# A change to a kernel

A Trainium2 kernel in raw Bass. Each change is traced through the code before it is run; then its result is given, and at the end why.

## The inputs

From the reference program:

~~~python
kernel_name = 'mk_conv_preact_d4_conv_nchw8_r4_adc212'
~~~

The reference program's inputs, by name, type and shape:

~~~text
x: float32 [2, 8, 256, 256]
L0_conv_w1: float32 [8, 256, 1024]
L0_conv_b1: float32 [8, 1024]
L0_conv_w2: float32 [8, 1024, 256]
L0_conv_b2: float32 [8, 256]
L1_conv_weight: float32 [8, 8, 3, 3]
L1_conv_bias: float32 [8]
L2_conv_w1: float32 [8, 256, 1024]
L2_conv_b1: float32 [8, 1024]
L2_conv_w2: float32 [8, 1024, 256]
L2_conv_b2: float32 [8, 256]
L3_conv_w1: float32 [8, 256, 1024]
L3_conv_b1: float32 [8, 1024]
L3_conv_w2: float32 [8, 1024, 256]
L3_conv_b2: float32 [8, 256]
~~~

## The kernel

This version passes the check below.

~~~python
from contextlib import ExitStack
import concourse.bass as bass
import concourse.mybir as mybir
F32 = mybir.dt.float32
F32R = mybir.dt.float32r
ALU = mybir.AluOpType
ACT = mybir.ActivationFunctionType
AX = mybir.AxisListType
B, C, N, D, H = 2, 8, 256, 256, 1024
PART = 128
DC = D // PART
NC = N // PART
TOK = B * N
HT = H // PART
NPAIR = C // 2
LAYERS = 3
EXPERTS = LAYERS * C
BCOLS = C * HT + C * DC
GN_EPS = 1e-5
RING = 4
KS = 3
ROWS = PART // C
OUTR = ROWS - (KS - 1)
NBLK = -(-D // OUTR)
LASTROW = D + 2 - ROWS
NP = N + 2
TILES = -(-NBLK // 2)
CRING = 3
DP = D + 2
BOTH = tuple(range(B))
CROSSED = (C - 2, C - 1, C, C + 1)
PASSES = ([(E, BOTH) for E in range(C - 2)]
          + [(E, (b,)) for pair in (CROSSED[0:2], CROSSED[2:4]) for b in range(B) for E in pair]
          + [(E, BOTH) for E in range(C + 2, EXPERTS)])
UNITS = HT * len(PASSES)
def pass_of(E, b):
    return next(p for p, (e, bs) in enumerate(PASSES) if e == E and b in bs)
def first_pass(E):
    return pass_of(E, 0)
def last_pass(E):
    return pass_of(E, B - 1)
def unit(p, t):
    return HT * p + t
def halved(p):
    return len(PASSES[p][1]) == 1
def width(p):
    return N * len(PASSES[p][1])
SPLITS = [(p, b) for p, (E, bs) in enumerate(PASSES) for b in bs]
def split_no(p, b):
    return SPLITS.index((p, b))
def evicted_by(p):
    return DC * (p + 1)
P6, P7, P8, P9, P10, P11, P12, P13 = (pass_of(E, b) for pair in (CROSSED[0:2], CROSSED[2:4])
                                      for b in range(B) for E in pair)
def split_steps():
    at = {}
    for p, b in SPLITS[2:]:
        if p in (P6, P7):
            at[unit(p - 1, 2)] = (p, b)
        elif p == P8:
            at[unit(P6, 5)] = (p, b)
        elif p == P9:
            at[unit(P7, 5)] = (p, b)
        elif p == P11:
            at[unit(P10, 4)] = (p, b)
        elif p == P13:
            at[unit(P12, 4)] = (p, b)
        elif p not in (P10, P12):
            at[unit(p - 1, 2 + 2 * b)] = (p, b)
    return at
def weight_steps():
    at = {}
    for E in range(1, EXPERTS):
        p = first_pass(E) - 1
        steps = [unit(p, t) for t in range(HT)]
        if E == C:
            steps = [unit(P9, t) for t in (4, 5, 6, 7)] + [unit(P10, t) for t in (0, 1, 2, 3)]
        elif E == C + 1:
            steps = [unit(P10, t) for t in (4, 5, 6, 7)] + [unit(P11, t) for t in (1, 3, 5, 7)]
        for k, u in enumerate(steps):
            at.setdefault(u, []).append((E, k))
    return at
SPLIT_AT = split_steps()
WEIGHTS_AT = weight_steps()
EARLY = 6
CONV_AT = {unit(P8, 7): (0,), unit(P9, 0): (1, 2, 3), unit(P9, 1): (4, 5), unit(P9, 3): (6, 7, 8), unit(P9, 4): (9,),
           unit(P10, 7): (10,), unit(P11, 0): (11, 12, 13), unit(P11, 1): (14, 15), unit(P11, 3): (16, 17, 18),
           unit(P11, 4): (19,)}
FIRST_TILES = {min(u for u in CONV_AT if CONV_AT[u][0] // TILES == b) - 1: b * TILES for b in range(B)}
def usual(p):
    return dict(sums=unit(p, 0), aggregate=unit(p, 1), mean=unit(p, 3), variance=unit(p, 5), eps=unit(p, 6),
                scale=unit(p, 7))
JOBS = [
    (0, BOTH, -1, {}),
    (2, BOTH, -1, dict(sums=4, aggregate=5, mean=7, variance=8, eps=8, scale=9)),
    (4, BOTH, -1, usual(2)),
    (0, BOTH, 0, usual(3)),
    (6, BOTH, -1, usual(4)),
    (2, BOTH, 0, usual(5)),
    (4, BOTH, 0, usual(P7)),
    (6, (0,), 0, dict(early=unit(P7, 6), sums=unit(P8, 2), aggregate=unit(P8, 2), mean=unit(P8, 3),
                      variance=unit(P8, 4), eps=unit(P8, 5), scale=unit(P8, 5))),
    (0, (0,), 0.5, dict(sums=unit(P9, 7), aggregate=unit(P9, 7), mean=unit(P9, 7), variance=unit(P9, 7),
                        eps=unit(P9, 7), scale=unit(P9, 7))),
    (6, (1,), 0, dict(early=unit(P10, 0), sums=unit(P10, 2), aggregate=unit(P10, 2), mean=unit(P10, 3),
                      variance=unit(P10, 4), eps=unit(P10, 5), scale=unit(P10, 5))),
    (0, (1,), 0.5, dict(sums=unit(P11, 7), aggregate=unit(P11, 7), mean=unit(P11, 7), variance=unit(P11, 7),
                        eps=unit(P11, 7), scale=unit(P11, 7))),
    (2, BOTH, 0.5, usual(P12)),
    (4, BOTH, 0.5, usual(pass_of(10, 0))),
    (6, BOTH, 0.5, usual(pass_of(12, 0))),
    (0, BOTH, 1, usual(pass_of(14, 0))),
    (2, BOTH, 1, usual(pass_of(16, 0))),
    (4, BOTH, 1, usual(pass_of(18, 0))),
    (6, BOTH, 1, usual(pass_of(20, 0))),
]
NJOBS = len(JOBS)
CONV_JOBS = {b: [J for J, (e, bs, of, _) in enumerate(JOBS) if of == 0 and b in bs] for b in range(B)}
LAST_CONV_JOB = {b: max(CONV_JOBS[b]) for b in range(B)}
def jobs_at(stage, u):
    return [J for J, job in enumerate(JOBS) if job[3].get(stage) == u]
def job_of(E, b):
    f, e = divmod(E, C)
    of = (-1, 0.5, 1)[f]
    return next(J for J, job in enumerate(JOBS) if job[2] == of and job[0] == e - e % 2 and b in job[1])
def weighed(J):
    return sum(len(job[1]) for job in JOBS[:J])
def rows_back(k):
    d, end = OUTR * k, min(OUTR * (k + 1), D)
    j = d - LASTROW + 1 if k == NBLK - 1 else 1
    parts = []
    while d < end:
        c = d // PART
        n = min(end, (c + 1) * PART) - d
        parts.append((j, n, c, d % PART))
        d, j = d + n, j + n
    return parts
PIECES_BACK = sum(len(rows_back(k)) for k in range(NBLK))
def blocks(q):
    b, i = divmod(q, TILES)
    return b, slice(2 * i, min(2 * i + 2, NBLK))
def tile_width(q):
    b, own = blocks(q)
    return own.stop - own.start
def build(nc, x, w1, b1, w2, b2, cw, cb, out):
    x1_dram = nc.dram_tensor("x1_scratch", (C, DP, TOK), F32, kind="Internal").ap()
    with ExitStack() as ctx:
        def sb(name, shape, dt=F32, where=ctx):
            return where.enter_context(nc.sbuf_tensor(name, shape, dt))
        def bank(name):
            return ctx.enter_context(nc.psum_tensor(name, [PART, 512], F32))
        def sem(name):
            return ctx.enter_context(nc.semaphore(name))
        XT = sb("XT", [PART, DC, B, C, N])
        W1raw = sb("W1raw", [PART, DC, H])
        W2raw = sb("W2raw", [PART, HT, D])
        W1h = sb("W1h", [PART, 2, DC, H], F32R)
        W1l = sb("W1l", [PART, 2, DC, H], F32R)
        W2h = sb("W2h", [PART, 2, HT, D], F32R)
        W2l = sb("W2l", [PART, 2, HT, D], F32R)
        Xh = sb("Xh", [PART, 2, DC, B, N], F32R)
        with ExitStack() as use:
            XN = sb("XN", [PART, 2, DC, B, N], F32, use)
        Xl = sb("Xl", [PART, 2, DC, B, N], F32R)
        ident = sb("ident", [PART, PART])
        ones_mean = sb("ones_mean", [PART, PART])
        half = sb("half", [PART, B])
        gelu_table = sb("gelu_table", [PART, B])
        bias_rows = sb("bias_rows", [BCOLS, LAYERS, PART])
        BT = sb("BT", [PART, LAYERS * BCOLS])
        BN = sb("BN", [PART, 2, B, 2, 6])
        MV = sb("MV", [PART, B, 2])
        MEAN = sb("MEAN", [PART, B])
        DM = sb("DM", [PART, B])
        Q = sb("Q", [PART, B])
        VE = sb("VE", [PART, B])
        RS = sb("RS", [PART, B])
        ST = sb("ST", [PART, NJOBS, 2 * B])
        CST = sb("CST", [PART, 2 * B])
        conv_rep = sb("conv_rep", [PART, C, KS * KS])
        conv_out = sb("conv_out", [PART, C * KS * KS])
        member = sb("member", [PART, NPAIR, 2, ROWS])
        group = sb("group", [PART, NPAIR])
        of_group = sb("of_group", [PART, NPAIR, 2])
        conv_bias = sb("conv_bias", [PART, 1])
        conv_mean = sb("conv_mean", [PART, 1])
        conv_abs = sb("conv_abs", [PART, C * KS * KS])
        conv_sum = sb("conv_sum", [PART, 1])
        conv_neg = sb("conv_neg", [PART, C, KS * KS])
        conv_sign = sb("conv_sign", [PART, C, KS * KS])
        diag = sb("diag", [PART, KS, C, ROWS])
        mask = sb("mask", [PART, KS, ROWS])
        band_tap = sb("band_tap", [PART, KS, ROWS, C])
        band_sum = sb("band_sum", [PART, ROWS, C])
        BAND = sb("BAND", [PART, KS, ROWS, C], F32R)
        with ExitStack() as use:
            CN = sb("CN", [PART, CRING, 2, NP], F32, use)
        Cl = sb("Cl", [PART, CRING, 2, NP], F32R)
        Ch = sb("Ch", [PART, CRING, 2, NP], F32R)
        with ExitStack() as use:
            NAT = sb("NAT", [PART, NPAIR, B, 2, NC, D], F32, use)
        with ExitStack() as use:
            XFIN = sb("XFIN", [PART, 2, DC, B, N], F32, use)
            OUTT = sb("OUTT", [PART, B, NC, D], F32, use)
        XC = sb("XC", [PART, B, NBLK, NP])
        with ExitStack() as use:
            HR = sb("HR", [PART, RING, TOK], F32, use)
        Hl = sb("Hl", [PART, RING, TOK], F32R)
        Hh = sb("Hh", [PART, RING, TOK], F32R)
        G1 = [bank(f"G1_{i}") for i in range(2)]
        ACC = [[bank(f"ACC_{i}_{m}") for m in range(DC)] for i in range(2)]
        STAT = bank("STAT")
        TR = bank("TR")
        ROT = [ACC[1][0], ACC[1][1], ACC[0][0], ACC[0][1]]
        x_first = [sem(f"x_first{i}") for i in range(2 * B)]
        x_in = [sem(f"x_in{g}") for g in range(1, NPAIR)]
        w1_in, w2_in, bias_in, conv_in = sem("w1_in"), sem("w2_in"), sem("bias_in"), sem("conv_in")
        consts, diag_zero = sem("consts"), sem("diag_zero")
        in_tr, in_evac_act, in_evac_dve = sem("in_tr"), sem("in_evac_act"), sem("in_evac_dve")
        bias_tr, bias_t = sem("bias_tr"), sem("bias_t")
        bn_done, mv_done, mean_mm, dm_done = sem("bn_done"), sem("mv_done"), sem("mean_mm"), sem("dm_done")
        q_done, var_mm, ve_done, rs_done, st_done = (sem("q_done"), sem("var_mm"), sem("ve_done"), sem("rs_done"),
                                                     sem("st_done"))
        whi, wlo = sem("whi"), sem("wlo")
        xn_done, xhi, xlo = sem("xn_done"), sem("xhi"), sem("xlo")
        g1_done, gelu_done, hhi, hlo, g2_done = (sem("g1_done"), sem("gelu_done"), sem("hhi"), sem("hlo"),
                                                 sem("g2_done"))
        evicted = sem("evicted")
        prep = sem("prep")
        x1_out, xc_in = sem("x1_out"), sem("xc_in")
        x1_last = [[sem(f"x1_last{e}{b}") for b in range(B)] for e in range(2)]
        xc_last = [sem(f"xc_last{b}") for b in range(B)]
        cst_done, pads = sem("cst_done"), sem("pads")
        cn_done, chi, clo, conv_mm, cbiased, cadded = (sem("cn_done"), sem("chi"), sem("clo"), sem("conv_mm"),
                                                       sem("cbiased"), sem("cadded"))
        x2_in = [sem(f"x2_in{b}") for b in range(B)]
        out_tr, out_evac = sem("out_tr"), sem("out_evac")
        out_st = [sem(f"out_st{b}") for b in range(B)]
        block = ctx.enter_context(nc.Block())
        def wait(eng, s, value):
            if value > 0:
                eng.wait_ge(s, value)
        def acc(p, m):
            return ACC[p % 2][m][:, 0:width(p)]
        def conv_bank(q):
            return (ACC[1 if q % TILES < EARLY else 0] + [TR])[q % TILES % CRING]
        def bank_of(i):
            return ROT[i] if i < 4 else ROT[i % 2] if i < 8 else TR
        def evacuated(i):
            return (in_evac_dve, i // 2 - 2) if i % 2 == 0 else (in_evac_act, i // 2 + 3)
        def same_slot(p):
            E, bs = PASSES[p]
            return [pass_of(E - 2, b) for b in bs] if E >= 2 else []
        @block.sync
        def _(sp):
            def load_x(g):
                for b in range(B):
                    sp.dma_start(NAT[:, g, b], x[b, 2 * g:2 * g + 2].rearrange("e (c p) d -> p e c d", p=PART)
                                 ).then_inc(x_in[g - 1], 16)
            def load_w1(E):
                f, e = divmod(E, C)
                wait(sp, wlo, 8 * E - 4)
                sp.dma_start(W1raw[:], w1[f][e].rearrange("(c p) h -> p c h", p=PART)).then_inc(w1_in, 16)
            def load_w2(E):
                f, e = divmod(E, C)
                wait(sp, wlo, 8 * E)
                sp.dma_start(W2raw[:], w2[f][e].rearrange("(t p) d -> p t d", p=PART)).then_inc(w2_in, 16)
            for i in range(2 * B):
                e, b = divmod(i, B)
                sp.dma_start(NAT[:, 0, b, e], x[b, e].rearrange("(c p) d -> p c d", p=PART)).then_inc(x_first[i], 16)
            load_w1(0)
            for f in range(LAYERS):
                sp.dma_start(bias_rows[0:C * HT, f, :], b1[f].rearrange("e (t p) -> (e t) p", p=PART)
                             ).then_inc(bias_in, 16)
                sp.dma_start(bias_rows[C * HT:BCOLS, f, :], b2[f].rearrange("e (c p) -> (e c) p", p=PART)
                             ).then_inc(bias_in, 16)
            load_w2(0)
            load_x(1)
            load_w1(1)
            for i in range(C):
                sp.dma_start(conv_rep[i:PART:C], cw[:, i].rearrange("o a b -> o (a b)").unsqueeze(0)
                             .broadcast_to([ROWS, C, KS * KS])).then_inc(conv_in, 16)
            sp.dma_start(conv_out[:], cw.rearrange("o i a b -> o (i a b)").unsqueeze(0)
                         .broadcast_to([ROWS, C, C * KS * KS])).then_inc(conv_in, 16)
            sp.dma_start(conv_bias[:], cb.unsqueeze(0).unsqueeze(2).broadcast_to([ROWS, C, 1])
                         ).then_inc(conv_in, 16)
            load_x(2)
            load_w2(1)
            load_x(3)
            def store_x1(e, bs, done):
                sp.wait_ge(evicted, evicted_by(pass_of(e, bs[-1])))
                cols = slice(bs[0] * N, (bs[-1] + 1) * N)
                rows = x1_dram[e, :, cols].rearrange("r (b n) -> r b n", n=N)
                for i, b in enumerate(bs):
                    sp.dma_start(rows[1:D + 1, i].rearrange("(c p) n -> p c n", p=PART), XT[:, :, b, e]
                                 ).then_inc(done, 16)
                sp.dma_start(rows[0:1], XT[0:1, 0, bs[0]:bs[-1] + 1, e]).then_inc(done, 16)
                sp.dma_start(rows[D + 1:DP], XT[PART - 1:PART, DC - 1, bs[0]:bs[-1] + 1, e]).then_inc(done, 16)
            def load_xc(e, bs, stored, value, done):
                if e == 0:
                    sp.wait_ge(in_tr, B * C)
                sp.wait_ge(stored, value)
                all_rows = slice(e, PART, C)
                written, further = slice(e, OUTR * C, C), slice(OUTR * C + e, PART, C)
                last = NBLK - 1
                for b in bs:
                    rows = x1_dram[e, :, b * N:(b + 1) * N]
                    sp.dma_start(XC[written, b, 0:last, 1:N + 1],
                                 rows[0:OUTR * last].rearrange("(k j) n -> j k n", j=OUTR)).then_inc(done, 16)
                    sp.dma_start(XC[further, b, 0:last - 1, 1:N + 1],
                                 rows[OUTR:OUTR * last].rearrange("(k j) n -> j k n", j=OUTR)[0:KS - 1]
                                 ).then_inc(done, 16)
                    sp.dma_start(XC[further, b, last - 1, 1:N + 1], rows[OUTR * last:OUTR * last + KS - 1]
                                 ).then_inc(done, 16)
                    sp.dma_start(XC[all_rows, b, last, 1:N + 1], rows[LASTROW:DP]).then_inc(done, 16)
            def give_back(q):
                b, own = blocks(q)
                sp.wait_ge(cadded, q + 1)
                for k in range(own.start, own.stop):
                    for j, n, c, p0 in rows_back(k):
                        sp.dma_start(XT[p0:p0 + n, c, b].rearrange("p o n -> p (o n)"),
                                     XC[j * C:(j + n) * C, b, k, 1:N + 1]).then_inc(x2_in[b], 16)
            for E in range(2, C + 1):
                if E >= 3:
                    store_x1(E - 3, BOTH, x1_out)
                load_w1(E)
                if E >= 3:
                    load_xc(E - 3, BOTH, x1_out, 64 * (E - 2), xc_in)
                load_w2(E)
            for e in (C - 2, C - 1):
                store_x1(e, (0,), x1_last[e - C + 2][0])
                load_xc(e, (0,), x1_last[e - C + 2][0], 48, xc_last[0])
            for q in range(TILES):
                give_back(q)
            store_x1(C - 2, (1,), x1_last[0][1])
            load_xc(C - 2, (1,), x1_last[0][1], 48, xc_last[1])
            load_w1(C + 1)
            store_x1(C - 1, (1,), x1_last[1][1])
            load_xc(C - 1, (1,), x1_last[1][1], 48, xc_last[1])
            load_w2(C + 1)
            for q in range(TILES, B * TILES):
                give_back(q)
            for E in range(C + 2, 2 * C):
                load_w1(E)
                load_w2(E)
            def store_out(e, b, n):
                sp.wait_ge(out_evac, 2 * n - 1 + b)
                sp.dma_start(out[b, e].rearrange("(c p) d -> p c d", p=PART), OUTT[:, b]).then_inc(out_st[b], 16)
            for e in range(C):
                load_w1(2 * C + e)
                if e >= 3:
                    store_out(e - 3, 0, e - 2)
                load_w2(2 * C + e)
                if e >= 3:
                    store_out(e - 3, 1, e - 2)
            for e in range(C - 3, C):
                for b in range(B):
                    store_out(e, b, e + 1)
            for b in range(B):
                sp.wait_ge(out_st[b], 16 * C)
        @block.gpsimd
        def _(pool):
            nc.gpsimd.memset(ident[:], 0.0).then_inc(diag_zero, 1)
            nc.gpsimd.memset(ones_mean[:], 1.0 / PART).then_inc(consts, 1)
            nc.gpsimd.memset(half[:], -0.5).then_inc(consts, 1)
            nc.gpsimd.memset(diag[:], 0.0).then_inc(diag_zero, 1)
            nc.gpsimd.memset(member[:], 0.0).then_inc(diag_zero, 1)
            pool.wait_ge(diag_zero, 1)
            nc.gpsimd.affine_select(out=ident[:], in_=ident[:], compare_op=ALU.not_equal, fill=1.0, base=0,
                                    pattern=[[-1, PART]], channel_multiplier=1).then_inc(consts, 1)
            pool.wait_ge(diag_zero, 3)
            for kw in range(KS):
                nc.gpsimd.affine_select(out=diag[:, kw], in_=diag[:, kw], compare_op=ALU.not_equal, fill=1.0,
                                        base=C * (1 - kw), pattern=[[-1, C], [-C, ROWS]], channel_multiplier=1
                                        ).then_inc(consts, 1)
            nc.gpsimd.affine_select(out=member[:], in_=member[:], compare_op=ALU.not_equal, fill=1.0, base=0,
                                    pattern=[[-2, NPAIR], [-1, 2], [-C, ROWS]], channel_multiplier=1
                                    ).then_inc(consts, 1)
            def rstd(J):
                bs = JOBS[J][1]
                own = slice(bs[0], bs[-1] + 1)
                pool.wait_ge(ve_done, J + 1)
                nc.gpsimd.tensor_tensor(RS[:, own], VE[:, own], half[:, own], ALU.pow).then_inc(rs_done, 1)
            def double_edges(b):
                pool.wait_ge(xc_in, 16 * 8 * (C - 2))
                pool.wait_ge(xc_last[b], 16 * 8)
                nc.gpsimd.tensor_copy(XC[:, b, :, 0:1], XC[:, b, :, 1:2]).then_inc(pads, 1)
                nc.gpsimd.tensor_copy(XC[:, b, :, NP - 1:NP], XC[:, b, :, N:N + 1]).then_inc(pads, 1)
                pool.wait_ge(pads, 2 + 2 * b)
            def normalise_tile(q):
                b, own = blocks(q)
                wait(pool, conv_mm, q - CRING + 1)
                nc.gpsimd.tensor_scalar(CN[:, q % CRING, 0:tile_width(q)], XC[:, b, own], CST[:, b:b + 1],
                                        CST[:, B + b:B + b + 1], ALU.mult, ALU.add).then_inc(cn_done, 1)
            for J in range(NJOBS):
                rstd(J)
                for b in range(B):
                    if J == LAST_CONV_JOB[b]:
                        double_edges(b)
                        pool.wait_ge(cst_done, 2 + 2 * b)
                        for q in range(b * TILES, (b + 1) * TILES):
                            normalise_tile(q)
        @block.scalar
        def _(act):
            def x_evac(i):
                e, b = divmod(i, B)
                act.wait_ge(in_tr, i + 1)
                if i < 4:
                    act.wait_ge(bn_done, i + 1)
                src = bank_of(i)
                nc.scalar.activation(XT[:, :, b, e], src[:].rearrange("p (c n) -> p c n", c=DC), ACT.Copy
                                     ).then_inc(in_evac_act, 1)
            def w_hi(E, k):
                par, free = E % 2, HT * (last_pass(E - 2) + 1) if E >= 2 else 0
                if k < 4:
                    act.wait_ge(w1_in, 16 * (E + 1))
                    wait(act, g1_done, free)
                    c, hh = divmod(k, 2)
                    at = slice(hh * 512, hh * 512 + 512)
                    dst, src = W1h[:, par, c, at], W1raw[:, c, at]
                else:
                    act.wait_ge(w2_in, 16 * (E + 1))
                    wait(act, g2_done, free)
                    at = slice(2 * (k - 4), 2 * (k - 4) + 2)
                    dst, src = W2h[:, par, at], W2raw[:, at]
                nc.scalar.activation(dst, src, ACT.Copy).then_inc(whi, 1)
            def x_hi(p, b):
                par = PASSES[p][0] % 2
                act.wait_ge(xn_done, split_no(p, b) + 1)
                nc.scalar.activation(Xh[:, par, :, b], XN[:, par, :, b], ACT.Copy).then_inc(xhi, 1)
            def gelu(u):
                p, t = divmod(u, HT)
                E, n = PASSES[p][0], width(p)
                f, e = divmod(E, C)
                act.wait_ge(g1_done, u + 1)
                wait(act, g2_done, u - RING + 1)
                act_of_layer = ACT.Gelu if f == LAYERS - 1 else ACT.Gelu_apprx_tanh
                col = BCOLS * f + HT * e + t
                nc.scalar.activation(HR[:, u % RING, 0:n], G1[u % 2][:, 0:n], act_of_layer,
                                     bias=BT[:, col:col + 1]).then_inc(gelu_done, 1)
                act.wait_ge(gelu_done, u + 1)
                nc.scalar.activation(Hh[:, u % RING, 0:n], HR[:, u % RING, 0:n], ACT.Copy
                                     ).then_inc(hhi, 1)
            def conv_high(q):
                b, own = blocks(q)
                w = tile_width(q)
                if q == 0:
                    act.wait_ge(prep, 5 + KS)
                act.wait_ge(cn_done, q + 1)
                nc.scalar.activation(Ch[:, q % CRING, 0:w], CN[:, q % CRING, 0:w], ACT.Copy
                                     ).then_inc(chi, 1)
                at = XC[:, b, own, 1:N + 1]
                nc.scalar.activation(at, at, ACT.Identity, bias=conv_bias[:, 0:1]).then_inc(cbiased, 1)
            def out_evac_step(E, b, src=TR):
                n = E - 2 * C
                act.wait_ge(out_tr, 2 * n + b + 1)
                wait(act, out_st[b], 16 * n)
                nc.scalar.activation(OUTT[:, b].rearrange("p c d -> p (c d)"), src[:], ACT.Copy
                                     ).then_inc(out_evac, 1)
            act.wait_ge(consts, 2)
            nc.scalar.activation(gelu_table[:], half[:], ACT.Gelu_apprx_tanh)
            for i in range(4):
                x_evac(i)
            for k in range(4):
                w_hi(0, k)
            for b in range(B):
                x_hi(0, b)
            for k in range(4, 8):
                w_hi(0, k)
            act.wait_ge(bias_t, 1)
            for u in range(UNITS):
                p, t = divmod(u, HT)
                E = PASSES[p][0]
                tiles = CONV_AT.get(u, ())
                ahead = [q for q in range(tiles[0] + 2, tiles[-1] + 3) if q // TILES == tiles[0] // TILES] if tiles else []
                for q in ahead[0:1]:
                    conv_high(q)
                gelu(u)
                for q in ahead[1:]:
                    conv_high(q)
                if u in FIRST_TILES:
                    for q in (FIRST_TILES[u], FIRST_TILES[u] + 1):
                        conv_high(q)
                if E == 0 and t in (0, 2):
                    x_evac(4 + t)
                for weight in WEIGHTS_AT.get(u, ()):
                    w_hi(*weight)
                if u in SPLIT_AT:
                    x_hi(*SPLIT_AT[u])
                if u == unit(P9, 7):
                    x_hi(P10, 0)
                if u == unit(P11, 7):
                    x_hi(P12, 1)
                if E == 1 and t % 2 == 0:
                    x_evac(8 + t)
                if E > 2 * C and t in (5, 7):
                    out_evac_step(E - 1, (t - 5) // 2)
            for b in range(B):
                out_evac_step(EXPERTS - 1, b, (TR, G1[0])[b])
        @block.vector
        def _(dve):
            def x_evac(i):
                e, b = divmod(i, B)
                dve.wait_ge(in_tr, i + 1)
                nc.vector.tensor_copy(XT[:, :, b, e], bank_of(i)[:].rearrange("p (c n) -> p c n", c=DC)
                                      ).then_inc(in_evac_dve, 1)
            def sums(J, channels=(0, 1)):
                e, bs, of, steps = JOBS[J]
                for b in bs:
                    for i in channels:
                        if of == 0:
                            dve.wait_ge(evicted, evicted_by(pass_of(e + i, b)))
                        elif of == 0.5:
                            dve.wait_ge(x2_in[b], 16 * PIECES_BACK)
                        elif of == 1:
                            dve.wait_ge(evicted, evicted_by(pass_of(C + e + i, b)))
                        nc.vector.bn_stats(BN[:, J % 2, b, i], XT[:, :, b, e + i]).then_inc(bn_done, 1)
            def aggregate(J):
                bs = JOBS[J][1]
                dve.wait_ge(bn_done, 2 * (weighed(J) + len(bs)))
                for b in bs:
                    nc.vector.bn_aggr(MV[:, b], BN[:, J % 2, b].rearrange("p i s -> p (i s)")).then_inc(mv_done, 1)
            def deviate(J):
                bs = JOBS[J][1]
                own = slice(bs[0], bs[-1] + 1)
                dve.wait_ge(mean_mm, J + 1)
                nc.vector.tensor_copy(MEAN[:, own], STAT[:, own])
                nc.vector.tensor_tensor(DM[:, own], MV[:, own, 0], STAT[:, own], ALU.subtract).then_inc(dm_done, 1)
                dve.wait_ge(dm_done, J + 1)
                for b in bs:
                    nc.vector.scalar_tensor_tensor(Q[:, b:b + 1], DM[:, b:b + 1], DM[:, b:b + 1], MV[:, b, 1:2],
                                                   ALU.mult, ALU.add).then_inc(q_done, 1)
            def add_eps(J):
                bs = JOBS[J][1]
                dve.wait_ge(var_mm, J + 1)
                nc.vector.tensor_scalar(VE[:, bs[0]:bs[-1] + 1], STAT[:, B + bs[0]:B + bs[-1] + 1], GN_EPS, None,
                                        ALU.add).then_inc(ve_done, 1)
            def scale_shift(J):
                bs = JOBS[J][1]
                own = slice(bs[0], bs[-1] + 1)
                dve.wait_ge(rs_done, J + 1)
                nc.vector.tensor_copy(ST[:, J, own], RS[:, own])
                nc.vector.scalar_tensor_tensor(ST[:, J, B + bs[0]:B + bs[-1] + 1], MEAN[:, own], -1.0, RS[:, own],
                                               ALU.mult, ALU.mult).then_inc(st_done, 1)
            def w_lo(E, k):
                par = E % 2
                dve.wait_ge(whi, 8 * E + k + 1)
                if k < 4:
                    c, hh = divmod(k, 2)
                    at = slice(hh * 512, hh * 512 + 512)
                    dst, src, high = W1l[:, par, c, at], W1raw[:, c, at], W1h[:, par, c, at]
                else:
                    at = slice(2 * (k - 4), 2 * (k - 4) + 2)
                    dst, src, high = W2l[:, par, at], W2raw[:, at], W2h[:, par, at]
                nc.vector.tensor_tensor(dst, src, high.bitcast(F32), ALU.subtract).then_inc(wlo, 1)
            def norm(p, b):
                E = PASSES[p][0]
                par, J = E % 2, job_of(E, b)
                dve.wait_ge(st_done, J + 1)
                if E >= 2:
                    dve.wait_ge(g1_done, HT * (pass_of(E - 2, b) + 1))
                nc.vector.tensor_scalar(XN[:, par, :, b], XT[:, :, b, E % C], ST[:, J, b:b + 1],
                                        ST[:, J, B + b:B + b + 1], ALU.mult, ALU.add).then_inc(xn_done, 1)
            def x_lo(p, b):
                par = PASSES[p][0] % 2
                dve.wait_ge(xhi, split_no(p, b) + 1)
                nc.vector.tensor_tensor(Xl[:, par, :, b], XN[:, par, :, b],
                                        Xh[:, par, :, b].bitcast(F32), ALU.subtract).then_inc(xlo, 1)
            def h_lo(u):
                n = width(u // HT)
                dve.wait_ge(hhi, u + 1)
                nc.vector.tensor_tensor(Hl[:, u % RING, 0:n], HR[:, u % RING, 0:n],
                                        Hh[:, u % RING, 0:n].bitcast(F32), ALU.subtract).then_inc(hlo, 1)
            def evict(p, bs=None):
                E, bs = PASSES[p][0], bs or PASSES[p][1]
                f, e = divmod(E, C)
                dve.wait_ge(g2_done, HT * (p + 1))
                if f == LAYERS - 1:
                    wait(dve, out_tr, 2 * (E - 2 * C) - 2)
                own = slice(bs[0], bs[-1] + 1)
                cols = slice(0, width(p)) if len(bs) == len(PASSES[p][1]) else slice(bs[0] * N, (bs[-1] + 1) * N)
                for m in range(DC):
                    at = XT[:, m, own, e]
                    dst = XFIN[:, E % 2, m, own] if f == LAYERS - 1 else at
                    col = BCOLS * f + C * HT + DC * e + m
                    nc.vector.scalar_tensor_tensor(dst, acc(p, m)[:, cols].rearrange("p (b n) -> p b n", n=N),
                                                   BT[:, col:col + 1], at, ALU.add, ALU.add).then_inc(evicted, 1)
            def to_partitions(b):
                dve.wait_ge(st_done, LAST_CONV_JOB[b] + 1)
                for g, J in enumerate(CONV_JOBS[b]):
                    nc.vector.tensor_scalar(of_group[:, g, :], ST[:, J, b:2 * B:B], group[:, g:g + 1], None, ALU.mult
                                            ).then_inc(cst_done, 1) if g == NPAIR - 1 else (
                        nc.vector.tensor_scalar(of_group[:, g, :], ST[:, J, b:2 * B:B], group[:, g:g + 1], None,
                                                ALU.mult))
                dve.wait_ge(cst_done, 2 * b + 1)
                nc.vector.tensor_reduce(CST[:, b:2 * B:B], of_group[:].rearrange("p g s -> p s g"), AX.X, ALU.add
                                        ).then_inc(cst_done, 1)
            def signs_and_means():
                dve.wait_ge(conv_in, 16 * (C + 2))
                dve.wait_ge(consts, 4 + KS)
                nc.vector.tensor_scalar(conv_neg[:], conv_rep[:], 0.0, None, ALU.is_lt).then_inc(prep, 1)
                nc.vector.scalar_tensor_tensor(conv_abs[:], conv_out[:], -1.0, conv_out[:], ALU.mult, ALU.max,
                                               accum_out=conv_sum[:]).then_inc(prep, 1)
                for kw in range(KS):
                    nc.vector.tensor_reduce(mask[:, kw], diag[:, kw].rearrange("p c j -> p j c"), AX.X, ALU.add
                                            ).then_inc(prep, 1)
                nc.vector.tensor_reduce(group[:], member[:].rearrange("p g i j -> p g (i j)"), AX.X, ALU.add
                                        ).then_inc(prep, 1)
                dve.wait_ge(prep, 3 + KS)
                nc.vector.scalar_tensor_tensor(conv_sign[:], conv_rep[:], 0.0, conv_neg[:], ALU.is_gt, ALU.subtract
                                               ).then_inc(prep, 1)
                nc.vector.tensor_scalar(conv_mean[:], conv_sum[:], 1.0 / (C * KS * KS), None, ALU.mult
                                        ).then_inc(prep, 1)
            def band(kh):
                before = 5 + KS + kh * (KS + 2)
                dve.wait_ge(prep, before)
                sign = conv_sign[:].rearrange("p o (a b) -> p a b o", a=KS)
                for kw in range(KS):
                    nc.vector.tensor_tensor(band_tap[:, kw],
                                            sign[:, kh, kw:kw + 1].broadcast_to([PART, ROWS, C]),
                                            mask[:, kw].unsqueeze(2).broadcast_to([PART, ROWS, C]), ALU.mult
                                            ).then_inc(prep, 1)
                dve.wait_ge(prep, before + KS)
                nc.vector.tensor_tensor(band_sum[:], band_tap[:, 0], band_tap[:, 1], ALU.add).then_inc(prep, 1)
                dve.wait_ge(prep, before + KS + 1)
                nc.vector.tensor_tensor(BAND[:, kh], band_sum[:], band_tap[:, 2], ALU.add).then_inc(prep, 1)
            def conv_low(q):
                w = tile_width(q)
                dve.wait_ge(chi, q + 1)
                nc.vector.tensor_tensor(Cl[:, q % CRING, 0:w], CN[:, q % CRING, 0:w],
                                        Ch[:, q % CRING, 0:w].bitcast(F32), ALU.subtract).then_inc(clo, 1)
            def conv_add(q):
                b, own = blocks(q)
                w = tile_width(q)
                dve.wait_ge(cbiased, q + 1)
                dve.wait_ge(conv_mm, q + 1)
                at = XC[:, b, own, 1:N + 1]
                nc.vector.scalar_tensor_tensor(at, conv_bank(q)[:, 0:w * N].rearrange("p (k n) -> p k n", k=w),
                                               conv_mean[:, 0:1], at, ALU.mult, ALU.add).then_inc(cadded, 1)
            for i in range(4):
                e, b = divmod(i, B)
                dve.wait_ge(in_tr, i + 1)
                nc.vector.bn_stats(BN[:, 0, b, e], ROT[i][:]).then_inc(bn_done, 1)
            aggregate(0)
            deviate(0)
            w_lo(0, 0)
            add_eps(0)
            w_lo(0, 1)
            scale_shift(0)
            dve.wait_ge(in_evac_act, B * 2)
            for b in range(B):
                norm(0, b)
            for b in range(B):
                w_lo(0, 2 + b)
                x_lo(0, b)
            dve.wait_ge(bias_tr, LAYERS)
            nc.vector.tensor_copy(BT[:], TR[:, 0:LAYERS * BCOLS]).then_inc(bias_t, 1)
            for k in range(4, 8):
                w_lo(0, k)
            dve.wait_ge(bias_t, 1)
            for u in range(UNITS):
                p, t = divmod(u, HT)
                E = PASSES[p][0]
                for J in jobs_at("aggregate", u):
                    if JOBS[J][3]["sums"] != u:
                        aggregate(J)
                if t == 2 and p > 0:
                    evict(p - 1)
                for J in jobs_at("sums", u):
                    if "early" in JOBS[J][3]:
                        sums(J, (1,))
                        aggregate(J)
                tiles = CONV_AT.get(u, ())
                if u - 1 in CONV_AT:
                    conv_add(CONV_AT[u - 1][-1])
                if tiles and tiles[0] % TILES < TILES - 1:
                    conv_low(tiles[0] + 1)
                h_lo(u)
                for q in tiles[1:]:
                    conv_add(q - 1)
                    if (q + 1) % TILES:
                        conv_low(q + 1)
                if E == 0 and t in (1, 3):
                    x_evac(4 + t)
                for weight in WEIGHTS_AT.get(u, ()):
                    w_lo(*weight)
                for J in range(NJOBS):
                    e, bs, of, steps = JOBS[J]
                    if steps.get("early") == u:
                        sums(J, (0,))
                    if steps.get("sums") == u and "early" not in steps:
                        if u == 4:
                            for i in (7, 8):
                                dve.wait_ge(*evacuated(i))
                        sums(J)
                        if steps["aggregate"] == u:
                            aggregate(J)
                    if steps.get("mean") == u:
                        deviate(J)
                    if steps.get("eps") == u:
                        add_eps(J)
                    if steps.get("scale") == u:
                        scale_shift(J)
                        for b in range(B):
                            if J == LAST_CONV_JOB[b]:
                                to_partitions(b)
                if u + 1 in SPLIT_AT:
                    norm(*SPLIT_AT[u + 1])
                if u in SPLIT_AT:
                    x_lo(*SPLIT_AT[u])
                if u in FIRST_TILES:
                    conv_low(FIRST_TILES[u])
                if u == unit(P9, 7):
                    norm(P10, 0)
                    x_lo(P10, 0)
                if u == unit(P11, 7):
                    norm(P12, 1)
                    x_lo(P12, 1)
                if E == 1 and t % 2 == 1:
                    x_evac(8 + t)
                if E == 1 and t == 6:
                    signs_and_means()
                if u == HT:
                    for i in (B * C - 1, B * C):
                        pass
                if E == 2 and t in (2, 4, 6):
                    band(t // 2 - 1)
            for b in range(B):
                evict(len(PASSES) - 1, (b,))
        @block.tensor
        def _(pe):
            def x_transpose(i):
                e, b = divmod(i, B)
                if i < 2 * B:
                    pe.wait_ge(x_first[i], 16)
                elif i % (2 * B) == 0:
                    pe.wait_ge(x_in[e // 2 - 1], 32)
                if i in (6, 7):
                    pe.wait_ge(*evacuated(i - 1))
                if i == 8:
                    pe.wait_ge(bias_t, 1)
                if i > 8:
                    pe.wait_ge(*evacuated(i))
                dst = bank_of(i)
                for c in range(DC):
                    for r in range(NC):
                        at = c * N + r * PART
                        ins = nc.tensor.transpose(dst[:, at:at + PART],
                                                  NAT[:, e // 2, b, e % 2, r, c * PART:(c + 1) * PART], ident[:])
                ins.then_inc(in_tr, 1)
            def stay_busy(n):
                for _ in range(n):
                    nc.tensor.matmul(G1[1][:, 0:PART], ident[:], ones_mean[:], start=True, stop=True)
            def mean_over_partitions(J):
                bs = JOBS[J][1]
                pe.wait_ge(mv_done, weighed(J) + len(bs))
                wait(pe, ve_done, J)
                nc.tensor.matmul(STAT[:, bs[0]:bs[-1] + 1], ones_mean[:], MV[:, bs[0]:bs[-1] + 1, 0], start=True,
                                 stop=True).then_inc(mean_mm, 1)
            def variance_over_partitions(J):
                bs = JOBS[J][1]
                pe.wait_ge(q_done, weighed(J) + len(bs))
                nc.tensor.matmul(STAT[:, B + bs[0]:B + bs[-1] + 1], ones_mean[:], Q[:, bs[0]:bs[-1] + 1], start=True,
                                 stop=True).then_inc(var_mm, 1)
            def g1(u):
                p, t = divmod(u, HT)
                E, bs = PASSES[p]
                par, n = E % 2, width(p)
                wait(pe, gelu_done, u - 1)
                if t == 0:
                    pe.wait_ge(xlo, split_no(p, bs[-1]) + 1)
                    pe.wait_ge(wlo, 8 * E + 4)
                col = slice(t * PART, (t + 1) * PART)
                parts = [(w, xx, c) for c in range(DC) for w, xx in ((W1l, Xh), (W1h, Xl), (W1h, Xh))]
                for i, (w, xx, c) in enumerate(parts):
                    rhs = xx[:, par, c, bs[0]:bs[-1] + 1].rearrange("p b n -> p (b n)")
                    ins = nc.tensor.matmul(G1[u % 2][:, 0:n], w[:, par, c, col], rhs,
                                           start=i == 0, stop=i == len(parts) - 1)
                ins.then_inc(g1_done, 1)
            def g2(u):
                p, t = divmod(u, HT)
                E, par, n = PASSES[p][0], PASSES[p][0] % 2, width(p)
                pe.wait_ge(hhi, u + 1)
                if t % 2 == 0:
                    pe.wait_ge(wlo, 8 * E + 5 + t // 2)
                if t == 0:
                    wait(pe, evicted, evicted_by(p - 2))
                    if p in (P9, P10, P11, P12):
                        pe.wait_ge(cadded, TILES * ((p - P9) // 2) + (EARLY if p in (P9, P11) else TILES))
                high, low = Hh[:, u % RING, 0:n], Hl[:, u % RING, 0:n]
                for m in range(DC):
                    col = slice(m * PART, (m + 1) * PART)
                    nc.tensor.matmul(acc(p, m), W2l[:, par, t, col], high, start=t == 0, stop=False)
                    nc.tensor.matmul(acc(p, m), W2h[:, par, t, col], high, start=False, stop=False)
                pe.wait_ge(hlo, u + 1)
                for m in range(DC):
                    col = slice(m * PART, (m + 1) * PART)
                    ins = nc.tensor.matmul(acc(p, m), W2h[:, par, t, col], low, start=False, stop=t == HT - 1)
                ins.then_inc(g2_done, 1)
            def conv_tile(q):
                w = tile_width(q)
                if q == 0:
                    pe.wait_ge(prep, 5 + KS + KS * (KS + 2))
                pe.wait_ge(chi, q + 1)
                wait(pe, cadded, q - CRING + 1)
                pe.wait_ge(evicted, evicted_by((P7 if q < TILES else P9) + (0 if q % TILES < EARLY else 1)))
                parts = [(xx, kh) for xx in (Ch, Cl) for kh in range(KS)]
                for i, (xx, kh) in enumerate(parts):
                    if i == KS:
                        pe.wait_ge(clo, q + 1)
                    ins = nc.tensor.matmul(conv_bank(q)[:, 0:w * N].rearrange("p (k n) -> p k n", k=w),
                                           BAND[:, kh].rearrange("p j o -> p (j o)"),
                                           xx[:, q % CRING, 0:w, kh:kh + N], start=i == 0, stop=i == len(parts) - 1)
                ins.then_inc(conv_mm, 1)
            def out_transpose(E, b, dst=TR):
                n = E - 2 * C
                pe.wait_ge(evicted, evicted_by(len(PASSES) - EXPERTS + E) + (b * DC if E == EXPERTS - 1 else 0))
                if dst is TR:
                    wait(pe, out_evac, 2 * n + b)
                for r in range(NC):
                    for c in range(DC):
                        at = r * D + c * PART
                        ins = nc.tensor.transpose(dst[:, at:at + PART], XFIN[:, E % 2, c, b, r * PART:(r + 1) * PART],
                                                  ident[:])
                ins.then_inc(out_tr, 1)
            pe.wait_ge(consts, 3)
            stay_busy(5)
            for i in range(4):
                x_transpose(i)
            stay_busy(5)
            mean_over_partitions(0)
            stay_busy(3)
            variance_over_partitions(0)
            pe.wait_ge(bias_in, 16 * 2 * LAYERS)
            for f in range(LAYERS):
                nc.tensor.transpose(TR[:, f * BCOLS:(f + 1) * BCOLS], bias_rows[:, f, :], ident[0:BCOLS, 0:BCOLS]
                                    ).then_inc(bias_tr, 1)
            stay_busy(16)
            for u in range(UNITS):
                p, t = divmod(u, HT)
                E = PASSES[p][0]
                waits_for_conv = p in (P10, P12)
                tiles = CONV_AT.get(u, ())
                if waits_for_conv and t == 0:
                    g2(u - 2)
                    g2(u - 1)
                g1(u)
                for q in tiles[0:1]:
                    conv_tile(q)
                if u >= 2 and not (waits_for_conv and t < 2):
                    g2(u - 2)
                for q in tiles[1:]:
                    conv_tile(q)
                for J in jobs_at("mean", u):
                    mean_over_partitions(J)
                for J in jobs_at("variance", u):
                    variance_over_partitions(J)
                if E == 0 and t < 4:
                    x_transpose(4 + t)
                if E == 1:
                    x_transpose(8 + t)
                if E > 2 * C and t in (4, 6):
                    out_transpose(E - 1, t // 2 - 2)
            for u in (UNITS - 2, UNITS - 1):
                g2(u)
            for b in range(B):
                out_transpose(EXPERTS - 1, b, (TR, G1[0])[b])
_INS = {"x": (B, C, N, D)}
for _l in ("L0", "L2", "L3"):
    _INS.update({f"{_l}_conv_w1": (C, D, H), f"{_l}_conv_b1": (C, H), f"{_l}_conv_w2": (C, H, D),
                 f"{_l}_conv_b2": (C, D)})
_INS.update({"L1_conv_weight": (C, C, KS, KS), "L1_conv_bias": (C,)})
def kernel(**inputs):
    import numpy as np
    import concourse.bacc as bacc
    from concourse.bass_utils import run_bass_kernel_spmd
    nc = bacc.Bacc("TRN2", target_bir_lowering=False, num_devices=1)
    arrays, t = {}, {}
    for name, shape in _INS.items():
        arrays[f"in_{name}"] = np.ascontiguousarray(inputs[name])
        t[name] = nc.dram_tensor(f"in_{name}", shape, F32, kind="ExternalInput").ap()
    out = nc.dram_tensor("out_x", (B, C, N, D), F32, kind="ExternalOutput").ap()
    layers = ("L0", "L2", "L3")
    build(nc, t["x"], *([t[f"{name}_conv_{p}"] for name in layers] for p in ("w1", "b1", "w2", "b2")),
          t["L1_conv_weight"], t["L1_conv_bias"], out)
    r = run_bass_kernel_spmd(nc, [arrays], core_ids=[0])
    return r.results[0]["out_x"]
~~~

## The check

Each version is built for the chip and then run in the instruction-level simulator with its race detector on. The run must end, and the outputs must be finite and agree with the reference within bounds. A version can fail by a data race, a semaphore race, a deadlock, NaN or inf, wrong values, a read of memory that it has not written, or a refusal by the build. The simulator fills memory that was never written with NaN and refuses most reads of bytes that still belong to an earlier tile.

## Change 1, to the kernel above

~~~diff
--- before.py
+++ after.py
@@ -82,10 +82,10 @@
     return at
 SPLIT_AT = split_steps()
 WEIGHTS_AT = weight_steps()
-EARLY = 6
+EARLY = (6, TILES)
 CONV_AT = {unit(P8, 7): (0,), unit(P9, 0): (1, 2, 3), unit(P9, 1): (4, 5), unit(P9, 3): (6, 7, 8), unit(P9, 4): (9,),
-           unit(P10, 7): (10,), unit(P11, 0): (11, 12, 13), unit(P11, 1): (14, 15), unit(P11, 3): (16, 17, 18),
-           unit(P11, 4): (19,)}
+           unit(P10, 4): (10,), unit(P10, 5): (11, 12), unit(P10, 6): (13,), unit(P10, 7): (14, 15),
+           unit(P11, 0): (16, 17), unit(P11, 1): (18, 19)}
 FIRST_TILES = {min(u for u in CONV_AT if CONV_AT[u][0] // TILES == b) - 1: b * TILES for b in range(B)}
 def usual(p):
     return dict(sums=unit(p, 0), aggregate=unit(p, 1), mean=unit(p, 3), variance=unit(p, 5), eps=unit(p, 6),
@@ -102,8 +102,8 @@
                       variance=unit(P8, 4), eps=unit(P8, 5), scale=unit(P8, 5))),
     (0, (0,), 0.5, dict(sums=unit(P9, 7), aggregate=unit(P9, 7), mean=unit(P9, 7), variance=unit(P9, 7),
                         eps=unit(P9, 7), scale=unit(P9, 7))),
-    (6, (1,), 0, dict(early=unit(P10, 0), sums=unit(P10, 2), aggregate=unit(P10, 2), mean=unit(P10, 3),
-                      variance=unit(P10, 4), eps=unit(P10, 5), scale=unit(P10, 5))),
+    (6, (1,), 0, dict(sums=unit(P10, 0), aggregate=unit(P10, 0), mean=unit(P10, 1), variance=unit(P10, 2),
+                      eps=unit(P10, 2), scale=unit(P10, 2))),
     (0, (1,), 0.5, dict(sums=unit(P11, 7), aggregate=unit(P11, 7), mean=unit(P11, 7), variance=unit(P11, 7),
                         eps=unit(P11, 7), scale=unit(P11, 7))),
     (2, BOTH, 0.5, usual(P12)),
@@ -243,7 +243,7 @@
         def acc(p, m):
             return ACC[p % 2][m][:, 0:width(p)]
         def conv_bank(q):
-            return (ACC[1 if q % TILES < EARLY else 0] + [TR])[q % TILES % CRING]
+            return (ACC[1 if q % TILES < EARLY[q // TILES] else 0] + [TR])[q % TILES % CRING]
         def bank_of(i):
             return ROT[i] if i < 4 else ROT[i % 2] if i < 8 else TR
         def evacuated(i):
@@ -664,15 +664,15 @@
                 for J in jobs_at("aggregate", u):
                     if JOBS[J][3]["sums"] != u:
                         aggregate(J)
-                if t == 2 and p > 0:
+                if u - 1 in CONV_AT:
+                    conv_add(CONV_AT[u - 1][-1])
+                if t == 2 and p > 0 and p not in (P10, P12):
                     evict(p - 1)
                 for J in jobs_at("sums", u):
                     if "early" in JOBS[J][3]:
                         sums(J, (1,))
                         aggregate(J)
                 tiles = CONV_AT.get(u, ())
-                if u - 1 in CONV_AT:
-                    conv_add(CONV_AT[u - 1][-1])
                 if tiles and tiles[0] % TILES < TILES - 1:
                     conv_low(tiles[0] + 1)
                 h_lo(u)
@@ -684,6 +684,8 @@
                     x_evac(4 + t)
                 for weight in WEIGHTS_AT.get(u, ()):
                     w_lo(*weight)
+                if u in (unit(P9, 7), unit(P11, 7)):
+                    evict(p)
                 for J in range(NJOBS):
                     e, bs, of, steps = JOBS[J]
                     if steps.get("early") == u:
@@ -720,9 +722,6 @@
                     x_evac(8 + t)
                 if E == 1 and t == 6:
                     signs_and_means()
-                if u == HT:
-                    for i in (B * C - 1, B * C):
-                        pass
                 if E == 2 and t in (2, 4, 6):
                     band(t // 2 - 1)
             for b in range(B):
@@ -786,7 +785,7 @@
                 if t == 0:
                     wait(pe, evicted, evicted_by(p - 2))
                     if p in (P9, P10, P11, P12):
-                        pe.wait_ge(cadded, TILES * ((p - P9) // 2) + (EARLY if p in (P9, P11) else TILES))
+                        pe.wait_ge(cadded, TILES * ((p - P9) // 2) + (EARLY[(p - P9) // 2] if p in (P9, P11) else TILES))
                 high, low = Hh[:, u % RING, 0:n], Hl[:, u % RING, 0:n]
                 for m in range(DC):
                     col = slice(m * PART, (m + 1) * PART)
@@ -803,7 +802,7 @@
                     pe.wait_ge(prep, 5 + KS + KS * (KS + 2))
                 pe.wait_ge(chi, q + 1)
                 wait(pe, cadded, q - CRING + 1)
-                pe.wait_ge(evicted, evicted_by((P7 if q < TILES else P9) + (0 if q % TILES < EARLY else 1)))
+                pe.wait_ge(evicted, evicted_by((P7 if q < TILES else P9) + (0 if q % TILES < EARLY[q // TILES] else 1)))
                 parts = [(xx, kh) for xx in (Ch, Cl) for kh in range(KS)]
                 for i, (xx, kh) in enumerate(parts):
                     if i == KS:
@@ -844,6 +843,9 @@
                 if waits_for_conv and t == 0:
                     g2(u - 2)
                     g2(u - 1)
+                    for J in jobs_at("mean", u - 1):
+                        mean_over_partitions(J)
+                        variance_over_partitions(J)
                 g1(u)
                 for q in tiles[0:1]:
                     conv_tile(q)
@@ -851,10 +853,11 @@
                     g2(u - 2)
                 for q in tiles[1:]:
                     conv_tile(q)
-                for J in jobs_at("mean", u):
-                    mean_over_partitions(J)
-                for J in jobs_at("variance", u):
-                    variance_over_partitions(J)
+                if u not in (unit(P9, 7), unit(P11, 7)):
+                    for J in jobs_at("mean", u):
+                        mean_over_partitions(J)
+                    for J in jobs_at("variance", u):
+                        variance_over_partitions(J)
                 if E == 0 and t < 4:
                     x_transpose(4 + t)
                 if E == 1:
~~~

### Trace

1. The diff, in order.
- `EARLY` becomes `(6, 10)`; `CONV_AT` moves tiles 10..19 to unit(P10,4)..unit(P11,1).
- Job 9 (channels 6,7 of batch 1) loses `early`; sums and aggregate at (P10,0), mean (P10,1), variance, eps and scale (P10,2).
- `conv_bank` indexes `EARLY[q // TILES]`: tiles 10..19 use ACC[1][0], ACC[1][1], TR.
- Vector: `conv_add` of the previous unit's last tile moves before `evict`; `evict(p - 1)` is skipped in P10 and P12; `evict(p)` is added at (P9,7) and (P11,7); a loop of `pass` goes.
- PE: the `cadded` wait in `g2` and the `evicted` wait in `conv_tile` use the tuple; the mean and variance of jobs 8 and 10 move after `g2(u - 1)` in the next pass.

2. Constants: TILES=10, CRING=3, P6..P13 are pass numbers 6..13, so unit(P9,7)=79, unit(P10,0)=80, unit(P11,0)=88. Every use of `EARLY` (three) is indexed. The index `(p - P9) // 2` gives 0 for P9 and 1 for P11.

3. Does each accumulator get evicted exactly once, in order? P8 at (P9,2), P9 at 79, P10 at (P11,2), P11 at 95, P12 at (P13,2). `evicted` still reaches DC*(p+1) per pass: 18, 20, 22, 24. The count closes.

4. Can `evict(P9)` at 79 deadlock? It waits `g2_done` 80. PE issues `g2(78)`, `g2(79)` at the start of iteration 80, and in iteration 79 the mean of job 8 is now skipped, so PE does not sit on `mv_done` first. `g2(79)` needs `hhi` 80 and `hlo` 80; `h_lo(79)` precedes the evict on Vector. Vector then runs job 8's sums and aggregate, PE runs mean (`mv_done` 16, `ve_done` 8), Vector deviates, PE runs variance, then `norm(P10, 0)`, `x_lo`, and PE's `g1(80)`. At 95 the same, with `g2(94)` needing `wlo` 80: `w_lo(9,7)` falls in the weights loop of 95, before the evict, its W2raw loaded by `load_w2(C + 1)` on `wlo` 72. No cycle. No other job has mean or variance at 79 or 95, so the skip drops nothing.

5. Job 9. Its sums at 80 wait `evicted` 18 and 20, both issued by then. `aggregate` is called by `if steps["aggregate"] == u` and skipped by the upper loop; `bn_done` 34 equals 2*(16+1). PE mean at 81 follows `g1(81)`, waiting `mv_done` 17 and `ve_done` 9. Deviate at 81 on Vector; PE variance at 82 after `g2(80)`; `add_eps` and `scale_shift` at 82 with Pool's `rstd(9)`, which follows tiles 0..9 and `rstd(8)`. STAT is rewritten only after `ve_done`, and the variance write only after `q_done`, so PE and Vector never share that bank at once; the PSUM page of the Trainium skill makes such an overlap an error. `to_partitions(1)` then raises `cst_done` to 4.

6. Will the first tiles be ready at 83? `FIRST_TILES` gives 83→10. On Scalar, `conv_high(10)` and `conv_high(11)` stand before `w_hi(8,7)`. They need `cn_done` 11, 12, so Pool's `double_edges(1)`, so `xc_last[1]` 128 (2 channels × 4 DMAs × 16). Sync order: store 6, load 6, `load_w1(9)` waiting `wlo` 68, store 7 waiting `evicted` 20, load 7, then `load_w2(9)` waiting `wlo` 72. `wlo` 68 is `w_lo(8,3)` at 79. `wlo` 72 is `w_lo(8,7)` at 83, needed only after load 7. The suspected ring through Scalar is open.

7. Coverage. Scalar: 10,11 at 83; ahead 12 at 84; 13,14 at 85; 15 at 86; 16,17 at 87; 18,19 at 88; none at 89. Vector `conv_low`: 10 at 83, 11 at 84, 12,13 at 85, 14 at 86, 15,16 at 87, 17,18 at 88, 19 at 89. `conv_add`: 10,11 at 85, 12 at 86, 13,14 at 87, 15,16 at 88, 17,18 at 89, 19 at 90. Each appears once, in order.

8. Can the tighter pace hang? Scalar's `conv_high(13)` before `gelu(85)` needs `conv_mm` 11, tile 10 on PE at 84. `conv_high(14)` after `gelu(85)` needs tile 11, on PE after `g1(85)` with `clo` 12 from 84. Tile 12 needs `clo` 13, issued by Vector at 85 before `h_lo(85)`. At 87 `conv_high(17)` needs tile 14, whose `clo` 15 came at 86 and `cadded` 12 at 85; tile 15 needs `clo` 16, issued before `h_lo(87)`. `g1(88)` needs `wlo` 76, `w_lo(9,3)` at 87 after `conv_add(14)`, satisfied by tile 14. At 89 tile 19 needs `cadded` 17 (tile 16, at 88) and `clo` 20 (before `h_lo(89)`). No wait points forward.

9. Are slots and banks free? Pool's `conv_mm` q-2 frees CN, Ch and Cl (Cl shares CN's bytes) before tile q enters the slot. Banks: tile 13 reuses ACC[1][0] of tile 10 with `cadded` 11; tile 12 takes TR, last read by tile 8, with `cadded` 10; tile 19 reuses tile 16's bank with `cadded` 17. Tiles 10 and 11 wait `evicted` 20, after P9 was read from ACC[1]. Meanwhile P10 accumulates in ACC[0], released by `cadded` 10.

10. P11 accumulates in ACC[1]: `g2(88)` at PE iteration 90 waits `cadded` 10+10=20. Tile 19 was issued at PE 89 and `conv_add(19)` is first on Vector at 90, so the wait is met and the bank is not overwritten early. `evict(P10)` next reads ACC[0] after `g2_done` 88. P12 waits `evicted` 22.

11. The reorder for batch 0: at (P9,2) `conv_add(5)` needs tile 5, on PE at (P9,1) with `g2(71)` before it. Then `evict(P8)`; tiles 6..9 wait `evicted` 18. No loop.

12. XT hazards: `evict(P9)` writes batch 1 channel 7, while give-backs 0..9 write batch 0. `evict(P11)` writes batch 0 channel 1, after `x2_in[0]` was met at 79 and after `norm(P11, 0)`. Give-backs 10..19 write batch 1 after `cadded` 11, by which time x1 stores (waited through `x1_out` and `x1_last`) and job 9's statistics (waited through `bn_done`) are finished.

13. All places close. The riskiest new access is tiles 16, 17 and 19 staying in ACC[1] up to P11's first accumulation; `pe.wait_ge(cadded, ...)` with value 20 closes it. The forecast is a pass.

Verdict before the run: it passes the check (chance of passing: 93 in 100).

### Result

The version passed the check. It also gave the right result on a Trainium2 chip.

## Why change 1 passed

A near version deadlocked:

~~~text
DeadlockException: Deadlock detected!
simulate(): machine quiescent with 50 timeline(s) still parked — deadlock:
  core 0 I-1323: parked on SemWait { wait: SyncWait { sync_type: semaphore, id: 129, ant_name: Some("xn_done"), wait_mode: sem_ge_imm, wait_value: Some(19), wait_reg: None }, receive_overhead_ns: 8 }
  core 0 I-300: parked on SemWait { wait: SyncWait { sync_type: semaphore, id: 128, ant_name: Some("wlo"), wait_mode: sem_ge_imm, wait_value: Some(80), wait_reg: None }, receive_overhead_ns: 0 }
[cut]
~~~

From that version to this one:

~~~diff
--- before.py
+++ after.py
@@ -683,8 +683,8 @@
                 if E == 0 and t in (1, 3):
                     x_evac(4 + t)
+                for weight in WEIGHTS_AT.get(u, ()):
+                    w_lo(*weight)
                 if u in (unit(P9, 7), unit(P11, 7)):
                     evict(p)
-                for weight in WEIGHTS_AT.get(u, ()):
-                    w_lo(*weight)
                 for J in range(NJOBS):
                     e, bs, of, steps = JOBS[J]
~~~

The riskiest place is Vector at unit(P11, 7), which is unit 95. There the added `evict(p)` waits `g2_done` 96, so `g2(94)` and `g2(95)` must have run.

P11 is expert 9, whose last weight piece is split in that same unit: `steps = [unit(P10, t) for t in (4, 5, 6, 7)] + [unit(P11, t) for t in (1, 3, 5, 7)]`. `g2(94)` has t = 6 and waits `wlo` 8·9+5+3 = 80, and `w_lo(9, 7)` is the 80th increment. In this version the loop with `w_lo(*weight)` stands before `evict(p)`, so the increment is issued first.

The near version had the two the other way round. Vector waited in `evict` for PE, PE for `wlo` 80, and `wlo` 80 stood behind the evict: a cycle. The message shows a wait on `wlo` 80; both `g2(94)` and `load_w2(10)` ask for that value, and the message does not say which is I-300. The `xn_done` 19 wait is likely Scalar's `x_hi(P12, 1)`, split 18, whose `norm(P12, 1)` also stood behind the evict.

Unit 79 is not exposed: P9 is expert 7 and needs only `wlo` 64. The deciding rule, that a wait blocks later instructions of its queue, comes from the code with the message.

The trace in hindsight. The forecast was right. Step 4 decided it: it set `evict` at 95 against `g2(94)` needing `wlo` 80 and found `w_lo(9,7)` issued before the evict, which is exactly what the near version lacked. Step 13 named another access as the riskiest, the `cadded` 20 wait for ACC[1]; its count holds. The pass settles the doubts of steps 6 and 8 about the tighter pace of tiles 10 to 19.

To carry over. When a blocking wait on another engine's result is moved earlier in a queue, list what that result still needs from the same queue and check that it is issued first, in each unit separately: here unit 95 depended on the order and unit 79 did not.
